# A change to a kernel

A Trainium2 kernel in Tile. Each change is traced through the code before it is run; then its result is given, and at the end why.

## The inputs

From the reference program:

~~~python
kernel_name = 'mk_recurrent_d1_jaxref_r8_b58ba0'
_drawn_inputs = setup_inputs
def setup_inputs(seed: int=0):
    np.random.seed(seed)
    _w = jnp.asarray
    def _L0_attn_setup():
        import jax, jax.numpy as jnp
        import numpy as np
        EMBED_DIM = 256
        NUM_HEADS = 32
        HEAD_DIM = EMBED_DIM // NUM_HEADS
        BATCH = 2
        SEQ_LEN = 256
        key = jax.random.key(seed)
        ks = jax.random.split(key, 5)
        scale = 1.0 / np.sqrt(EMBED_DIM)
        x = jax.random.normal(ks[0], (BATCH, SEQ_LEN, EMBED_DIM), dtype=jnp.float32)
        Wq = jax.random.normal(ks[1], (EMBED_DIM, EMBED_DIM), dtype=jnp.float32) * scale
        Wk = jax.random.normal(ks[2], (EMBED_DIM, EMBED_DIM), dtype=jnp.float32) * scale
        Wv = jax.random.normal(ks[3], (EMBED_DIM, EMBED_DIM), dtype=jnp.float32) * scale
        Wo = jax.random.normal(ks[4], (EMBED_DIM, EMBED_DIM), dtype=jnp.float32) * scale
        return {'x': x, 'Wq': Wq, 'Wk': Wk, 'Wv': Wv, 'Wo': Wo}
    _L0_attn_in = _L0_attn_setup()
    def _L0_ffn_setup():
        import jax, jax.numpy as jnp
        import numpy as np
        N_GROUP = 8
        TOPK_GROUP = 3
        TOP_K = 6
        ROUTED_SCALE = 1.0
        key = jax.random.key(seed)
        ks = jax.random.split(key, 8)
        B, S, H, I, E = (2, 256, 256, 128, 32)
        SI = 2 * I
        s = 0.02
        return {'hidden_states': jax.random.normal(ks[0], (B, S, H), jnp.float32), 'gate_weight': jax.random.normal(ks[1], (E, H), jnp.float32) * s, 'w1': jax.random.normal(ks[2], (E, I, H), jnp.float32) * s, 'w2': jax.random.normal(ks[3], (E, H, I), jnp.float32) * s, 'w3': jax.random.normal(ks[4], (E, I, H), jnp.float32) * s, 'sw1': jax.random.normal(ks[5], (SI, H), jnp.float32) * s, 'sw2': jax.random.normal(ks[6], (H, SI), jnp.float32) * s, 'sw3': jax.random.normal(ks[7], (SI, H), jnp.float32) * s}
    _L0_ffn_in = _L0_ffn_setup()
    _d = {'L0_attn_x': _L0_attn_in['x'], 'L0_attn_Wq': _L0_attn_in['Wq'], 'L0_attn_Wk': _L0_attn_in['Wk'], 'L0_attn_Wv': _L0_attn_in['Wv'], 'L0_attn_Wo': _L0_attn_in['Wo'], 'L0_ffn_gate_weight': _L0_ffn_in['gate_weight'], 'L0_ffn_w1': _L0_ffn_in['w1'], 'L0_ffn_w2': _L0_ffn_in['w2'], 'L0_ffn_w3': _L0_ffn_in['w3'], 'L0_ffn_sw1': _L0_ffn_in['sw1'], 'L0_ffn_sw2': _L0_ffn_in['sw2'], 'L0_ffn_sw3': _L0_ffn_in['sw3']}
    _x0 = _d['L0_attn_x']
    _d['L0_attn_x'] = jax.random.normal(jax.random.fold_in(jax.random.key(seed), 1), (8, 512, 256), dtype=_x0.dtype)
    del _x0
    return _d
def setup_inputs(seed=0):
    import zlib
    import numpy as np
    out = dict(_drawn_inputs(seed))
    spreads = {}
    factors = {'L0_attn_Wq': 7.196,
     'L0_attn_Wk': 7.267,
     'L0_attn_Wv': 7.167,
     'L0_attn_Wo': 7.189,
     'L0_ffn_gate_weight': 8.0,
     'L0_ffn_w1': 8.0,
     'L0_ffn_w2': 8.0,
     'L0_ffn_w3': 8.0,
     'L0_ffn_sw1': 7.606,
     'L0_ffn_sw2': 7.551,
     'L0_ffn_sw3': 7.53}
    for name, (base, spread) in spreads.items():
        noise = np.random.default_rng([zlib.crc32(name.encode()), seed]).standard_normal(out[name].shape)
        drawn = base * np.exp(spread * noise) if base else spread * noise
        out[name] = jnp.asarray(drawn.astype(out[name].dtype))
    for name, factor in factors.items():
        out[name] = (out[name] * factor).astype(out[name].dtype)
    return out
~~~

## The kernel

This version passes the check below.

~~~python
import itertools
import math
from contextlib import ExitStack
import concourse.bass as bass
import concourse.tile as tile
from concourse import mybir
from concourse._compat import with_exitstack
from concourse.bass import ds
from concourse.masks import make_identity
F32 = mybir.dt.float32
F16 = mybir.dt.float16
I32 = mybir.dt.int32
AF = mybir.ActivationFunctionType
ALU = mybir.AluOpType
AX = mybir.AxisListType
PSUM = bass.MemoryType.PSUM
MARKS = {}
PROXY = lambda e: e
def mark(i, label):
    MARKS[i.ins.name] = label
    return i
DRAM = bass.MemoryType.DRAM
P = 128
H = 256
T = 4096
NE = 32
NG = 8
K = 6
GT = 4
NGRP = T // (P * GT)
BLOCKS = [1, 1, 2, 2, 1, 1]
CAPS = [128, 128, 256, 256, 128, 128]
LOW = [48, 48, 128, 128, 48, 48]
SIZE = [128, 256, 256]
BUF = [0, 1, 2, 1, 0, 2]
LIVE = 5
NDVE = 2
PLAN = """
x0 s n0 x1 z0 r0 n1@0 x2 W4@0 z1 r1 n2@0 W8@0 A g0 x3 r2 n3 g1 z2 z3 W20 B u16 L
r3 g2 u16 x4 g3 n4 a0 r4 c0 u2 c0 u2 c0 u2 c0 u2 g4 a1 x5 n5 r5 c1 u2 c1 u2 c1 u2 c1 u2 g5 u16
a2 c2 u2 c2 u2 c2 u2 c2 u2 a3 x6 n6 r6 c3 u2 c3 u2 c3 u2 c3 u2 g6 x7 n7 r7 g7 u16
a4 c4 u2 c4 u2 c4 u2 c4 u2 a5 c5 u2 c5 u2 c5 u2 c5 u2 u99 a6 a7
"""
NGT = 8
BIG = 262144.0
NEG = -1.0e30
LOWEST = -3.0e38
MARK = 3.0e38
WS = 16.0
IWS = 1.0 / 16.0
HS = 1.0 / 256.0
GS = 0.25
SM = 16.0 / math.sqrt(8.0)
TRIPLE = ((0, 0), (0, 1), (1, 0))
@with_exitstack
def moe_attention_kernel(ctx: ExitStack, tc: tile.TileContext, x, gate, wall, sw13, sw2, aw, out):
    nc = tc.nc
    V, A, G, PE, SP = map(PROXY, (nc.vector, nc.scalar, nc.gpsimd, nc.tensor, nc.sync))
    NB = len(BLOCKS)
    first = [sum(BLOCKS[:b]) for b in range(NB)]
    const = ctx.enter_context(tc.tile_pool(name="const", bufs=1))
    dram = ctx.enter_context(tc.tile_pool(name="dram", bufs=1, space=DRAM))
    def ct(shape, dtype, name):
        return const.tile(shape, dtype, tag=name, name=name)
    ident = ct([P, P], F16, "ident")
    tri = ct([P, P], F16, "tri")
    ones = ct([P, P], F16, "ones")
    mhalf = ct([P, 2], F32, "mhalf")
    base = ct([P, NB, NE], F16, "base")
    lim = ct([P, NB, NE], F16, "lim")
    flag = ct([P, NB], F32, "flag")
    gw = ct([P, 2, 2, NE], F16, "gw")
    AW = ct([P, 2, 4, 2, H], F16, "AW")
    Wh = [ct([P, 2, 768], F16, f"W{e}") for e in range(NE)]
    SW = ct([P, 2, 1024], F16, "SW")
    SW2 = ct([P, 2, 512], F16, "SW2")
    wk = ct([P, NGRP, GT, K], F32, "wk")
    gidx = ct([P, NGRP, GT, K], I32, "gidx")
    gdat = ct([P, GT, 16], F32, "gdat")
    edat = ct([P, GT, 34], F32, "edat")
    xs = [dram.tile([NE * n, 512], F16, name=f"xs{i}") for i, n in enumerate(SIZE)]
    xs = [xs[i] for i in BUF]
    ys = [dram.tile([NE * CAPS[b], H], F32, name=f"ys{b}") for b in range(NB)]
    comb = dram.tile([NGRP, P, GT, NE], F32, name="comb")
    psA = ctx.enter_context(tc.tile_pool(name="psA", bufs=2, space=PSUM))
    psY = ctx.enter_context(tc.tile_pool(name="psY", bufs=2, space=PSUM))
    psB = ctx.enter_context(tc.tile_pool(name="psB", bufs=4, space=PSUM))
    def bg(shape, dtype, name):
        return psB.tile(shape, dtype, tag="bg", name=name)
    main = ExitStack()
    moe = main.enter_context(tc.tile_pool(name="moe", bufs=2))
    live = main.enter_context(tc.tile_pool(name="live", bufs=LIVE))
    ep = main.enter_context(tc.tile_pool(name="ep", bufs=2))
    rp = main.enter_context(tc.tile_pool(name="route", bufs=1))
    start = ExitStack()
    wp = start.enter_context(tc.tile_pool(name="start", bufs=3))
    make_identity(nc, ident)
    V.memset(ones, 1.0)
    V.memset(tri, 1.0)
    G.affine_select(out=tri, in_=tri, compare_op=ALU.is_gt, fill=0.0, base=0, pattern=[[1, P]], channel_multiplier=-1)
    V.memset(mhalf, -0.5)
    V.memset(flag, 0.0)
    V.memset(gdat, LOWEST)
    V.memset(edat, LOWEST)
    bi = rp.tile([P, NE], I32, name="bi")
    G.iota(bi, pattern=[[1, NE]], base=0, channel_multiplier=0)
    for b in range(NB):
        V.tensor_scalar(base[:, b, :], bi, CAPS[b] / P, None, ALU.mult)
        V.tensor_scalar(lim[:, b, :], bi, 1.0, float(CAPS[b]), ALU.add, ALU.mult)
    zero = Wh[NE - 1][:, 1, :512]
    V.memset(zero, 0.0)
    def split(hi, lo, src, scale):
        A.activation(hi, src, AF.Copy, scale=scale)
        V.scalar_tensor_tensor(lo, src, scale, hi, ALU.mult, ALU.subtract)
    def zero_rows(b, eng, e0=0):
        n = CAPS[b] - LOW[b]
        v = xs[b][: NE * CAPS[b], :].rearrange("(e r) f -> r e f", e=NE)
        for q in range(e0, NE, 4):
            mark(eng.dma_start(v[LOW[b] :, q : q + 4, :], zero[:n].unsqueeze(1).to_broadcast([n, 4, 512])), f"Z{b}")
    def load_small():
        g32 = wp.tile([P, 2, NE], F32, tag="wst", name="g32")
        SP.dma_start(g32, gate)
        split(gw[:, 0], gw[:, 1], g32, WS)
    XS, xnT, M = {}, {}, {}
    def raw(g):
        return xnT[g].rearrange("p a b -> p (a b)").bitcast(F32).rearrange("p (t h) -> p t h", t=GT)
    def norm(g):
        xsg = ep.tile([P, GT, 512], F16, tag="XS", name=f"XS{g}", bufs=3)
        XS[g] = xsg
        xt = raw(g)
        mv = rp.tile([P, GT, 2], F32, tag="mv", name="mv", bufs=2)
        rs = rp.tile([P, GT], F32, tag="rs", name="rs", bufs=2)
        nb = rp.tile([P, GT], F32, tag="nb", name="nb", bufs=2)
        for h in range(2) if g == 0 else [None]:
            ts = range(GT) if h is None else range(h * 2, h * 2 + 2)
            part = slice(ts[0], ts[-1] + 1)
            for t in ts:
                st = rp.tile([P, 6], F32, tag="st", name="st", bufs=2)
                mark(V.bn_stats(st, xt[:, t, :]), f"N{g}")
                V.bn_aggr(mv[:, t, :], st)
            V.tensor_scalar(rs[:, part], mv[:, part, 1], 1e-5, None, ALU.add)
            if h is None:
                inverse_root(rs)
            else:
                G.tensor_tensor(rs[:, part], rs[:, part], mhalf, ALU.pow)
            V.scalar_tensor_tensor(nb[:, part], mv[:, part, 0], -1.0, rs[:, part], ALU.mult, ALU.mult)
            for t in ts:
                A.activation(xsg[:, t, :H], xt[:, t, :], AF.Identity, bias=nb[:, t : t + 1], scale=rs[:, t : t + 1])
                xn = rp.tile([P, H], F32, tag="xn", name="xn", bufs=2)
                if g < NDVE:
                    V.tensor_scalar(xn, xt[:, t, :], rs[:, t : t + 1], nb[:, t : t + 1], ALU.mult, ALU.add)
                else:
                    A.activation(xn, xt[:, t, :], AF.Identity, bias=nb[:, t : t + 1], scale=rs[:, t : t + 1])
                V.tensor_tensor(xsg[:, t, H:], xn, xsg[:, t, :H], ALU.subtract)
    def inverse_root(v):
        y = rp.tile([P, GT], F32, tag="iy", name="iy")
        a = rp.tile([P, GT], F32, tag="ia", name="ia")
        bits = y.bitcast(I32)
        V.tensor_scalar(bits, v.bitcast(I32), 1, None, ALU.logical_shift_right)
        V.tensor_scalar(bits, bits, -1.0, float(0x5F3759DF), ALU.mult, ALU.add)
        for i in range(3):
            V.tensor_tensor(a, y, y, ALU.mult)
            V.scalar_tensor_tensor(a, a, -0.5, v, ALU.mult, ALU.mult)
            V.scalar_tensor_tensor(v if i == 2 else y, a, 1.5, y, ALU.add, ALU.mult)
    def load_x(g, n):
        xnT[g] = live.tile([P, 4, 512], F16, tag="xnT", name=f"xnT{g}")
        xt = raw(g)
        for t in range(0, GT, n):
            r = (g * GT + t) * P
            mark(SP.dma_start(xt[:, t : t + n, :], x[r : r + n * P, :].rearrange("(t p) h -> p t h", p=P)), f"X{g}")
    SEL = {}
    def route(b, g):
        gi = g - first[b]
        xsg = XS[g]
        for h in range(2):
            tp = bg([P, 4, 256], F16, f"tp{g}_{h}")
            for t in range(2):
                for c in range(4):
                    PE.transpose(tp[:, c, t * P : t * P + P], xsg[:, h * 2 + t, c * P : c * P + P], ident)
            moved = A.copy(xnT[g][:, :, h * 256 : h * 256 + 256], tp)
        lp = bg([P, GT, NE], F32, f"lp{g}")
        for t in range(GT):
            n = 0
            for c in range(2):
                for xh, wh in TRIPLE:
                    PE.matmul(lp[:, t, :], xnT[g][:, xh * 2 + c, t * P : t * P + P], gw[:, wh, c, :], start=(n == 0), stop=(n == 5))
                    n += 1
        V.tensor_reduce(gdat[:, :, :NG], lp.rearrange("p t (g i) -> p t g i", g=NG), AX.X, ALU.max)
        m8 = rp.tile([P, GT, 8], F32, tag="m8", name="m8")
        gsel = rp.tile([P, GT, 16], F32, tag="sel", name="gsel")
        nmx = ep.tile([P, GT], F32, tag="nmx", name="nmx", bufs=LIVE)
        lg = ep.tile([P, GT, NE], F32, tag="lg", name="lg", bufs=LIVE)
        A.copy(lg, lp)
        for t in range(GT):
            V.max(m8[:, t, :], gdat[:, t, :NG])
        V.tensor_scalar(nmx, m8[:, :, 0], -IWS, None, ALU.mult)
        V.memset(m8[:, :, 3:], LOWEST)
        for t in range(GT):
            V.match_replace(gsel[:, t, :], m8[:, t, :], gdat[:, t, :], MARK)
        pen = rp.tile([P, GT, NG], F32, tag="pen", name="pen")
        V.tensor_scalar(pen, gsel[:, :, :NG], 1e38, NEG, ALU.is_lt, ALU.mult)
        V.tensor_tensor(
            edat[:, :, :NE].rearrange("p t (g i) -> p t g i", g=NG),
            lp.rearrange("p t (g i) -> p t g i", g=NG),
            pen.unsqueeze(3).to_broadcast([P, GT, NG, NE // NG]),
            ALU.add,
        )
        e8 = rp.tile([P, GT, 8], F32, tag="e8", name="e8")
        esel = rp.tile([P, GT, 34], F32, tag="sel", name="esel")
        for t in range(GT):
            V.max(e8[:, t, :], edat[:, t, :NE])
        V.memset(e8[:, :, K:], LOWEST)
        for t in range(GT):
            V.match_replace(esel[:, t, :], e8[:, t, :], edat[:, t, :], MARK)
        S = ep.tile([P, GT, NE], F16, tag="S", name=f"S{g}", bufs=LIVE)
        SEL[g] = S
        V.tensor_scalar(S, esel[:, :, :NE], 1e38, None, ALU.is_gt)
        rk = bg([P, GT, NE], F32, f"rk{g}")
        done = [base[:, b, :]] + [SEL[q][:, t, :] for q in range(first[b], g) for t in range(GT)]
        for t in range(GT):
            PE.matmul(rk[:, t, :], tri, S[:, t, :], start=True, stop=False)
            for n, s in enumerate(done):
                PE.matmul(rk[:, t, :], ones, s, start=False, stop=(n == len(done) - 1))
            done.append(S[:, t, :])
        cap = CAPS[b]
        pos = ep.tile([P, GT, NE], F32, tag="pos", name="pos", bufs=LIVE)
        V.scalar_tensor_tensor(pos, rk, 1.0, S, ALU.add, ALU.mult)
        beyond = rp.tile([P, GT, NE], F32, tag="sel", name="beyond")
        V.tensor_tensor(beyond, pos, lim[:, b, :].unsqueeze(1).to_broadcast([P, GT, NE]), ALU.is_gt)
        V.scalar_tensor_tensor(pos, beyond, BIG, pos, ALU.mult, ALU.add)
        p8 = ep.tile([P, GT, 8], F32, tag="p8", name="p8", bufs=LIVE)
        for t in range(GT):
            mark(V.max(p8[:, t, :], pos[:, t, :]), f"R{g}")
        six = ep.tile([P, GT, K], I32, tag="six", name=f"six{g}")
        V.tensor_scalar(six, p8[:, :, :K], -1.0, None, ALU.add)
        ANCHOR[g] = moved.ins, V.tensor_scalar(gidx[:, g], p8[:, :, :K], -1.0, float(NE * cap - 1), ALU.add, ALU.min).ins
        scat = []
        for t in range(GT):
            for k in range(K):
                i = G.indirect_dma_start(
                    out=xs[b][:], out_offset=bass.IndirectOffsetOnAxis(ap=six[:, t, k : k + 1], axis=0),
                    in_=xsg[:, t, :], in_offset=None, bounds_check=NE * cap - 1, oob_is_err=False,
                )
                scat.append(mark(i, f'S{g}'))
        for n, i in enumerate(scat):
            for q in SCAT.setdefault(b, []) + scat[:n]:
                tc.declare_no_dep(i.ins, q.ins, reason="each scatter writes rows of its own")
        SCAT[b] += scat
        if gi == BLOCKS[b] - 1:
            cn = bg([P, NE], F32, f"cn{b}")
            todo = [(SEL[q], t) for q in range(first[b], g + 1) for t in range(GT)]
            for n, (s, t) in enumerate(todo):
                PE.matmul(cn, ones, s[:, t, :], start=(n == 0), stop=(n == len(todo) - 1))
            V.tensor_reduce(flag[:, b : b + 1], cn, AX.X, ALU.max)
            V.tensor_scalar(flag[:, b : b + 1], flag[:, b : b + 1], float(cap), None, ALU.is_gt)
        WEIGH[g] = lg, nmx, S, pos, p8
    def weigh_exp(g, after):
        lg, nmx, S, pos, p8 = WEIGH[g]
        z = rp.tile([P, GT], F32, tag="z", name="z", bufs=2)
        with tc.issue_after(after):
            for t in range(GT):
                A.activation(lg[:, t, :], lg[:, t, :], AF.Exp, bias=nmx[:, t : t + 1], scale=IWS, accum_out=z[:, t : t + 1])
        WEIGH[g] = lg, z, S, pos, p8
    def weigh(g):
        ex, z, S, pos, p8 = WEIGH.pop(g)
        zs = rp.tile([P, GT], F32, tag="zs", name="zs")
        V.tensor_tensor(ex, ex, S, ALU.mult)
        V.tensor_reduce(zs, ex, AX.X, ALU.add)
        V.scalar_tensor_tensor(z, z, 1e-20, zs, ALU.mult, ALU.add)
        V.reciprocal(z, z)
        V.tensor_tensor(ex, ex, z.unsqueeze(2).to_broadcast([P, GT, NE]), ALU.mult)
        SP.dma_start(comb[g], ex)
        for t in range(GT):
            eq = rp.tile([P, K, NE], F32, tag="eq", name="eq")
            V.tensor_tensor(
                eq, pos[:, t, :].unsqueeze(1).to_broadcast([P, K, NE]), p8[:, t, :K].unsqueeze(2).to_broadcast([P, K, NE]), ALU.is_equal
            )
            V.tensor_tensor(eq, eq, ex[:, t, :].unsqueeze(1).to_broadcast([P, K, NE]), ALU.mult)
            V.tensor_reduce(wk[:, g, t, :], eq, AX.X, ALU.add)
    SCAT, WEIGH, ANCHOR = {}, {}, {}
    XL = {}
    WL = {}
    def attention_weights():
        for i in range(4):
            t32 = wp.tile([P, 2, H], F32, tag="wst", name=f"aw{i}")
            SP.dma_start(t32, aw[:, i])
            split(AW[:, 0, i], AW[:, 1, i], t32, 1.0)
    def shared_weights():
        for i in range(2):
            t32 = wp.tile([P, 512], F32, tag="wst", name=f"sw{i}")
            SP.dma_start(t32, sw13[:, i])
            split(SW[:, 0, i * 512 : i * 512 + 512], SW[:, 1, i * 512 : i * 512 + 512], t32, WS)
        t32 = wp.tile([P, 512], F32, tag="wst", name="sw2")
        SP.dma_start(t32, sw2)
        split(SW2[:, 0], SW2[:, 1], t32, WS)
    def expert_weights(e):
        w32 = wp.tile([P, 768], F32, tag="wst", name=f"w{e}")
        WL[e] = mark(SP.dma_start(w32, wall[:, e]), f'W')
        split(Wh[e][:, 0], Wh[e][:, 1], w32, WS)
    def product(dst, lhs, rhs):
        for m in range(2):
            n = 0
            for c in range(2):
                for a, b in TRIPLE:
                    PE.matmul(dst[:, m, :], lhs(a, c, m), rhs(b, c), start=(n == 0), stop=(n == 5))
                    n += 1
    def gram(g):
        M[g] = live.tile([P, 2, 2, H], F16, tag="M", name=f"M{g}")
        xsg = XS[g]
        ps = bg([P, 2, H], F32, f"G{g}")
        for m in range(2):
            n = 0
            for t in range(GT):
                for a, b in TRIPLE:
                    PE.matmul(ps[:, m, :], xsg[:, t, a * H + m * P : a * H + m * P + P], xsg[:, t, b * H : b * H + H], start=(n == 0), stop=(n == 11))
                    n += 1
        split(M[g][:, 0], M[g][:, 1], ps, GS)
    def attention(g):
        gm = M[g]
        def hl(name):
            return ep.tile([P, 2, 2, H], F16, tag="hl", name=name, bufs=1)
        ps = bg([P, 2, H], F32, f"T{g}")
        product(ps, lambda a, c, m: gm[:, a, c, m * P : m * P + P], lambda b, c: AW[:, b, 1, c, :])
        t1 = hl("t1")
        split(t1[:, 0], t1[:, 1], ps, GS)
        ps = bg([P, 2, H], F32, f"S{g}")
        product(ps, lambda a, c, m: AW[:, a, 0, c, m * P : m * P + P], lambda b, c: t1[:, b, c, :])
        mx = rp.tile([P, 2], F32, tag="mx", name="mx")
        mark(V.tensor_reduce(mx, ps, AX.X, ALU.max), f'A{g}')
        V.tensor_scalar(mx, mx, -SM, None, ALU.mult)
        sm = rp.tile([P, 2], F32, tag="sm", name="sm")
        for m in range(2):
            last = A.activation(ps[:, m, :], ps[:, m, :], AF.Exp, bias=mx[:, m : m + 1], scale=SM, accum_out=sm[:, m : m + 1])
        weigh_exp(g, last.ins)
        V.reciprocal(sm, sm)
        am = hl("am")
        for m in range(2):
            A.activation(am[:, 0, m, :], ps[:, m, :], AF.Copy, scale=sm[:, m : m + 1])
            V.scalar_tensor_tensor(am[:, 1, m, :], ps[:, m, :], sm[:, m : m + 1], am[:, 0, m, :], ALU.mult, ALU.subtract)
        ps = bg([P, 2, H], F32, f"U{g}")
        product(ps, lambda a, c, m: am[:, a, c, m * P : m * P + P], lambda b, c: AW[:, b, 3, c, :])
        um = hl("um")
        split(um[:, 0], um[:, 1], ps, 1.0)
        ps = bg([P, 2, H], F32, f"M{g}")
        product(ps, lambda a, c, m: AW[:, a, 2, c, m * P : m * P + P], lambda b, c: um[:, b, c, :])
        split(M[g][:, 0], M[g][:, 1], ps, 1.0)
    def layer1(ps1, ps3, w, xt):
        for m, ps in ((0, ps1), (1, ps3)):
            i = 0
            for c in range(2):
                for a, b in TRIPLE:
                    PE.matmul(ps, w(a, c, m), xt(b, c), start=(i == 0), stop=(i == 5))
                    i += 1
    def gated(pool, ps1, ps3, n, hi, lo, tag, bufs):
        s = pool.tile([P, n], F32, tag=tag, name="s", bufs=bufs)
        A.activation(s, ps1, AF.Silu, scale=IWS)
        h = pool.tile([P, n], F32, tag=tag, name="h", bufs=bufs)
        V.scalar_tensor_tensor(h, ps3, HS, s, ALU.mult, ALU.mult)
        A.copy(hi, h)
        V.tensor_tensor(lo, h, hi, ALU.subtract)
    def unit(b, u):
        cap = CAPS[b]
        ws = [Wh[(u * 256 + j * P) // cap] for j in range(2)]
        rows = slice(u * 256, u * 256 + 256)
        xt = moe.tile([P, 4, 256], F16, tag="xt", name=f"xt{b}_{u}", bufs=3)
        mark(SP.dma_start_transpose(out=xt[:], in_=xs[b][rows, :]), f"T{b}")
        ps = psA.tile([P, 2, 256], F32, tag="a", name=f"a{b}_{u}")
        for o in range(0, 256, cap):
            w = ws[o // P]
            layer1(
                ps[:, 0, o : o + cap], ps[:, 1, o : o + cap],
                lambda a, c, m: w[:, a, c * 256 + m * P : c * 256 + m * P + P],
                lambda a, c: xt[:, a * 2 + c, o : o + cap],
            )
        hh = moe.tile([P, 2, 256], F16, tag="hh", name="hh")
        gated(moe, ps[:, 0, :], ps[:, 1, :], 256, hh[:, 0, :], hh[:, 1, :], "m", 4)
        py = psY.tile([P, 2, H], F32, tag="y", name=f"y{b}_{u}")
        for j in range(2):
            for n, (a, q) in enumerate(TRIPLE):
                PE.matmul(py[:, j, :], hh[:, a, j * P : j * P + P], ws[j][:, q, 512:], start=(n == 0), stop=(n == 2))
        yt = moe.tile([P, 2, H], F32, tag="yt", name="yt")
        mark(A.copy(yt, py), f"Y{b}")
        SP.dma_start(ys[b][rows, :].rearrange("(j p) h -> p j h", p=P), yt)
    def shared(pool, xt, name):
        sh = pool.tile([P, 2, 2, 512], F16, tag="sh", name=f"sh{name}", bufs=1)
        for j in range(2):
            p1 = bg([P, 512], F32, f"s1{name}_{j}")
            p3 = bg([P, 512], F32, f"s3{name}_{j}")
            layer1(p1, p3, lambda a, c, m: SW[:, a, c * 512 + m * 256 + j * P : c * 512 + m * 256 + j * P + P], lambda a, c: xt[:, a * 2 + c, :])
            gated(pool, p1, p3, 512, sh[:, j, 0, :], sh[:, j, 1, :], "g", 2)
        return sh
    def outer(ps, xt, sh, m, t):
        n = 0
        for j in range(2):
            for a, q in TRIPLE:
                PE.matmul(ps[:, 0, :], sh[:, j, a, t * P : t * P + P], SW2[:, q, j * H : j * H + H], start=(n == 0), stop=(n == 5))
                n += 1
        n = 0
        for c in range(2):
            for a, q in TRIPLE:
                PE.matmul(ps[:, 1, :], xt[:, a * 2 + c, t * P : t * P + P], m[:, q, c, :], start=(n == 0), stop=(n == 5))
                n += 1
    def combine(b, g):
        sh = shared(late, xnT[g], f"c{g}")
        for t in range(GT):
            r = (g * GT + t) * P
            xr = late.tile([P, H], F32, tag="xr", name=f"xr{g}_{t}", bufs=3)
            SP.dma_start(xr, x[r : r + P, :])
            gt = []
            for k in range(K):
                gk = late.tile([P, H], F32, tag="gt", name=f"gt{g}_{t}_{k}", bufs=NGT)
                mark(G.indirect_dma_start(
                    out=gk[:], out_offset=None, in_=ys[b][:],
                    in_offset=bass.IndirectOffsetOnAxis(ap=gidx[:, g, t, k : k + 1], axis=0),
                ), f"G{g}")
                gt.append(gk)
            ps = bg([P, 2, H], F32, f"o{g}_{t}")
            outer(ps, xnT[g], sh, M[g], t)
            acc = late.tile([P, H], F32, tag="acc", name="acc", bufs=2)
            prev = ps[:, 0, :]
            for k in range(K):
                V.scalar_tensor_tensor(acc, gt[k], wk[:, g, t, k : k + 1], prev, ALU.mult, ALU.add)
                prev = acc
            finish(acc, ps, xr)
            SP.dma_start(out[r : r + P, :], xr)
            yield
    def finish(acc, ps, xr):
        A.activation(acc, acc, AF.Silu)
        V.tensor_tensor(acc, acc, ps[:, 1, :], ALU.mult)
        V.tensor_tensor(xr, acc, xr, ALU.add)
    of = [b for b in range(NB) for _ in range(BLOCKS[b])]
    work = iter([(b, u) for b in range(NB) for u in range(NE * CAPS[b] // 256)])
    experts = iter(range(NE))
    open_ = {}
    late = None
    def emit(what, n):
        nonlocal late
        if what == "x":
            load_x(n, 1 if n == 0 else 2 if n == 1 else 4)
        elif what == "s":
            load_small()
        elif what == "n":
            norm(n)
        elif what == "z":
            zero_rows(n, SP, NE // 2 if n == 3 else 0)
        elif what == "r":
            route(of[n], n)
        elif what == "k":
            weigh(n)
        elif what == "g":
            gram(n)
        elif what == "a":
            attention(n)
            weigh(n)
        elif what == "W":
            for e in itertools.islice(experts, n):
                expert_weights(e)
        elif what == "A":
            attention_weights()
        elif what == "B":
            shared_weights()
        elif what == "L":
            start.close()
            late = main.enter_context(tc.tile_pool(name="late", bufs=2))
        elif what == "u":
            for b, u in itertools.islice(work, n):
                unit(b, u)
        elif what == "c":
            if n not in open_:
                open_[n] = combine(of[n], n)
            next(open_[n])
    for step in PLAN.split():
        step, _, behind = step.partition("@")
        with ExitStack() as st:
            if behind:
                for i in ANCHOR[int(behind)]:
                    st.enter_context(tc.issue_after(i))
            emit(step[0], int(step[1:] or 0))
    for b, u in work:
        unit(b, u)
    for g in range(NGRP):
        for _ in open_.pop(g, None) or combine(of[g], g):
            pass
    main.close()
_INS = ["x", "gate", "wall", "sw13", "sw2", "aw"]
def kernel(**inputs):
    import numpy as _np
    import concourse.bacc as _bacc
    import concourse.tile as _tile
    from concourse import mybir as _mybir
    from concourse.bass_utils import run_bass_kernel_spmd as _run
    g = {k: _np.asarray(v) for k, v in inputs.items()}
    x = _np.ascontiguousarray(g["L0_attn_x"]).reshape(T, H)
    def chunks(w):
        return w.reshape(2, P, -1).transpose(1, 0, 2)
    gate = chunks(g["L0_ffn_gate_weight"].T)
    w1 = g["L0_ffn_w1"].transpose(2, 0, 1).reshape(2, P, NE, P)
    w3 = g["L0_ffn_w3"].transpose(2, 0, 1).reshape(2, P, NE, P)
    w13 = _np.stack([w1, w3], axis=0).transpose(2, 3, 1, 0, 4).reshape(P, NE, 512)
    w2 = g["L0_ffn_w2"].transpose(2, 0, 1)
    wall = _np.concatenate([w13, w2], axis=2)
    s1, s3 = chunks(g["L0_ffn_sw1"].T), chunks(g["L0_ffn_sw3"].T)
    sw13 = _np.concatenate([s1, s3], axis=2)
    sw2 = chunks(g["L0_ffn_sw2"].T).reshape(P, 512)
    aw = _np.stack([chunks(g["L0_attn_Wq"]), chunks(g["L0_attn_Wk"]), chunks(g["L0_attn_Wv"].T), chunks(g["L0_attn_Wo"])], axis=1)
    data = dict(x=x, gate=gate, wall=wall, sw13=sw13, sw2=sw2, aw=aw)
    nc = _bacc.Bacc("TRN2", target_bir_lowering=False, num_devices=1)
    arrays, args = {}, []
    for name in _INS:
        a = _np.ascontiguousarray(data[name])
        arrays[f"in_{name}"] = a
        args.append(nc.dram_tensor(f"in_{name}", a.shape, _mybir.dt.from_np(a.dtype), kind="ExternalInput").ap())
    o = nc.dram_tensor("out_0", (T, H), F32, kind="ExternalOutput").ap()
    with _tile.TileContext(nc, schedule_with_timeline_sim=True) as tc:
        moe_attention_kernel(tc, *args, o)
    r = _run(nc, [arrays], core_ids=[0])
    return r.results[0]["out_0"].reshape(8, 512, H)
~~~

## The check

Each version is built for the chip and then run in the instruction-level simulator with its race detector on. The run must end, and the outputs must be finite and agree with the reference within bounds. A version can fail by a data race, a semaphore race, a deadlock, NaN or inf, wrong values, a read of memory that it has not written, or a refusal by the build. The simulator fills memory that was never written with NaN and refuses most reads of bytes that still belong to an earlier tile. Tile gives a tile its slot at its first write; tiles of one tag take their slots in the order in which the code first writes them, while other ready work may be reordered; a deadlock over slots is found when the kernel is built.

## Change 1, to the kernel above

~~~diff
--- before.py
+++ after.py
@@ -36,12 +36,15 @@
 LIVE = 5
 NDVE = 2
 PLAN = """
-x0 s n0 x1 z0 r0 n1@0 x2 W4@0 z1 r1 n2@0 W8@0 A g0 x3 r2 n3 g1 z2 z3 W20 B u16 L
-r3 g2 u16 x4 g3 n4 a0 r4 c0 u2 c0 u2 c0 u2 c0 u2 g4 a1 x5 n5 r5 c1 u2 c1 u2 c1 u2 c1 u2 g5 u16
-a2 c2 u2 c2 u2 c2 u2 c2 u2 a3 x6 n6 r6 c3 u2 c3 u2 c3 u2 c3 u2 g6 x7 n7 r7 g7 u16
-a4 c4 u2 c4 u2 c4 u2 c4 u2 a5 c5 u2 c5 u2 c5 u2 c5 u2 u99 a6 a7
+x0 s n0 x1 z0 r0 n1@0 x2 W4@0 z1 r1 n2@0 W8@0 A g0 x3 z2 r2 n3 g1 z3 W20 B u16 L
+r3 g2 u16 x4 g3 n4 a0 k0 r4 c0 u2 c0 u2 c0 u2 c0 u2 g4 a1 k1 x5 n5 r5 c1 u2 c1 u2 c1 u2 c1 u2 g5 u16
+a2 k2 c2 u2 c2 u2 c2 u2 c2 u2 a3 k3 x6 n6 r6 c3 u2 c3 u2 c3 u2 c3 u2 g6 x7 n7 r7 g7 u16
+a4 k4 c4 u2 c4 u2 c4 u2 c4 u2 a5 k5 c5 u2 c5 u2 c5 u2 c5 u2 u99 a6 k6 a7 k7
 """
 NGT = 8
+NSH = 1
+NPA = 2
+NPY = 2
 BIG = 262144.0
 NEG = -1.0e30
 LOWEST = -3.0e38
@@ -82,9 +85,9 @@
     xs = [xs[i] for i in BUF]
     ys = [dram.tile([NE * CAPS[b], H], F32, name=f"ys{b}") for b in range(NB)]
     comb = dram.tile([NGRP, P, GT, NE], F32, name="comb")
-    psA = ctx.enter_context(tc.tile_pool(name="psA", bufs=2, space=PSUM))
-    psY = ctx.enter_context(tc.tile_pool(name="psY", bufs=2, space=PSUM))
-    psB = ctx.enter_context(tc.tile_pool(name="psB", bufs=4, space=PSUM))
+    psA = ctx.enter_context(tc.tile_pool(name="psA", bufs=NPA, space=PSUM))
+    psY = ctx.enter_context(tc.tile_pool(name="psY", bufs=NPY, space=PSUM))
+    psB = ctx.enter_context(tc.tile_pool(name="psB", bufs=8 - NPA - NPY, space=PSUM))
     def bg(shape, dtype, name):
         return psB.tile(shape, dtype, tag="bg", name=name)
     main = ExitStack()
@@ -107,13 +110,14 @@
     for b in range(NB):
         V.tensor_scalar(base[:, b, :], bi, CAPS[b] / P, None, ALU.mult)
         V.tensor_scalar(lim[:, b, :], bi, 1.0, float(CAPS[b]), ALU.add, ALU.mult)
-    zero = Wh[NE - 1][:, 1, :512]
-    V.memset(zero, 0.0)
+    ZERO = Wh[NE - 1][:, 1, :512]
+    V.memset(ZERO, 0.0)
     def split(hi, lo, src, scale):
         A.activation(hi, src, AF.Copy, scale=scale)
         V.scalar_tensor_tensor(lo, src, scale, hi, ALU.mult, ALU.subtract)
     def zero_rows(b, eng, e0=0):
         n = CAPS[b] - LOW[b]
+        zero = ZERO
         v = xs[b][: NE * CAPS[b], :].rearrange("(e r) f -> r e f", e=NE)
         for q in range(e0, NE, 4):
             mark(eng.dma_start(v[LOW[b] :, q : q + 4, :], zero[:n].unsqueeze(1).to_broadcast([n, 4, 512])), f"Z{b}")
@@ -278,7 +282,7 @@
             V.tensor_tensor(eq, eq, ex[:, t, :].unsqueeze(1).to_broadcast([P, K, NE]), ALU.mult)
             V.tensor_reduce(wk[:, g, t, :], eq, AX.X, ALU.add)
     SCAT, WEIGH, ANCHOR = {}, {}, {}
-    XL = {}
+    SH = {}
     WL = {}
     def attention_weights():
         for i in range(4):
@@ -382,7 +386,7 @@
         mark(A.copy(yt, py), f"Y{b}")
         SP.dma_start(ys[b][rows, :].rearrange("(j p) h -> p j h", p=P), yt)
     def shared(pool, xt, name):
-        sh = pool.tile([P, 2, 2, 512], F16, tag="sh", name=f"sh{name}", bufs=1)
+        sh = pool.tile([P, 2, 2, 512], F16, tag="sh", name=f"sh{name}", bufs=NSH)
         for j in range(2):
             p1 = bg([P, 512], F32, f"s1{name}_{j}")
             p3 = bg([P, 512], F32, f"s3{name}_{j}")
@@ -401,7 +405,7 @@
                 PE.matmul(ps[:, 1, :], xt[:, a * 2 + c, t * P : t * P + P], m[:, q, c, :], start=(n == 0), stop=(n == 5))
                 n += 1
     def combine(b, g):
-        sh = shared(late, xnT[g], f"c{g}")
+        sh = SH.get(g) or shared(late, xnT[g], f"c{g}")
         for t in range(GT):
             r = (g * GT + t) * P
             xr = late.tile([P, H], F32, tag="xr", name=f"xr{g}_{t}", bufs=3)
@@ -445,13 +449,14 @@
             zero_rows(n, SP, NE // 2 if n == 3 else 0)
         elif what == "r":
             route(of[n], n)
-        elif what == "k":
-            weigh(n)
         elif what == "g":
             gram(n)
         elif what == "a":
             attention(n)
+        elif what == "k":
             weigh(n)
+        elif what == "h":
+            SH[n] = shared(late, xnT[n], f"c{n}")
         elif what == "W":
             for e in itertools.islice(experts, n):
                 expert_weights(e)
@@ -478,6 +483,9 @@
             emit(step[0], int(step[1:] or 0))
     for b, u in work:
         unit(b, u)
+    for g in list(WEIGH):
+        if len(WEIGH[g][1].shape) and g in WEIGH:
+            weigh(g)
     for g in range(NGRP):
         for _ in open_.pop(g, None) or combine(of[g], g):
             pass
~~~

### Trace

1. The hunks, in order.
 - PLAN: `z2` moves from after `g1` to between `x3` and `r2`. A `kN` follows each `aN`. This touches DRAM buffer `xs[2]`, the SP queue and the order of scatters. New constants `NSH = 1`, `NPA = 2`, `NPY = 2`.
 - PSUM pools: `bufs` become `NPA`, `NPY`, `8 - NPA - NPY`.
 - `zero` becomes `ZERO`, with a local alias in `zero_rows`.
 - `XL = {}` becomes `SH = {}`.
 - `shared`: the `sh` tag takes `bufs=NSH`.
 - `combine`: `SH.get(g) or shared(...)`.
 - `emit`: `a` loses its `weigh(n)`; `k` moves below it; `h` is new.
 - After the unit loop: a sweep over `list(WEIGH)`.

2. The move of `z2`: which bytes? `BLOCKS = [1,1,2,2,1,1]` gives `first = [0,1,2,4,6,7]`, so block 2 holds groups 2 and 3. `BUF[2] = 2`, so its buffer is the third DRAM tile, 32*256 = 8192 rows of 512 F16. `zero_rows(2, SP, 0)` has n = 256 - 128 = 128 and q = 0, 4, ..., 28: eight DMAs, each writing rows 128..255 of four experts. The first trip covers experts 0..3, a middle one (q = 12) experts 12..15, the last experts 28..31. All 32 are covered.
 Earlier these writes came after `r2`'s scatters and would have wiped any group-2 row at position 128 or higher within its expert. Now they precede both `r2` and `r3`, so such a row survives. Contents can only move towards the right ones.

3. Does the source of those zeros still hold zeros at the new point? `ZERO = Wh[NE - 1][:, 1, :512]` is the lo half of `Wh[31]`. Its only later writer is `split` in `expert_weights(31)`. Experts issued before: `W4`, `W8` give 0..11; `W20` gives 12..31 and stands after both `z2` and `z3`. Program order is therefore memset, z0, z1, z2, z3, then the overwrite, and Tile orders the overwrite after the reads of that tile. Inside `zero_rows` the local `zero = ZERO` is assigned before `zero[:n]`, with n = 128 partitions, legal. Closed by `W20` following `z3`.

4. Are the scatters of group 2 ordered after the zeroing? The scatter names `out=xs[b][:]`, the whole tile, so the first of the 24 overlaps all eight zeroing DMAs, and Tile gives it waits. The later ones carry `tc.declare_no_dep(i.ins, q.ins, ...)`. Could a later scatter lose the edge to z2 because it was only inherited through an earlier scatter?
 The declaration lists only `SCAT.setdefault(b, []) + scat[:n]`, never a `Z2` instruction. Suppose the tracker kept only the newest writer. All scatters are then still issued from Pool, and the Trainium skill's DMA page says waits are made by the issuing sequencer before dispatch. Once the first scatter has waited for full completion of the z2 DMAs, the next ones on that sequencer are issued after those bytes landed. That is not an argument from completion order: the wait itself stands before the later issues. It does rest on the first scatter being first on Pool.

5. Group 3 used to be separated from group 2 by z2: r2 scatters, z2, r3 scatters. Now r3's scatters follow r2's with the dependence declared away, so both sets can be in flight together. Do they touch the same row? The row comes from `rk`, the sum of `base`, the `ones` products over `SEL[q]` for q in `range(first[b], g)` and over the earlier tiles of group g itself (`done.append(S[:, t, :])`), and the `tri` product. For g = 3, q = 2 contributes all four tiles of S2, so each expert's positions continue after group 2's count. Rows are distinct. Entries pushed by `BIG` exceed `NE * cap - 1` = 8191 and are dropped by `bounds_check`. The declared reason holds across the two groups.

6. Does the reader of `xs[2]` still see all writers? The transpose for block 2 reads `xs[b][rows, :]`. It previously needed z2 and the r3 scatters directly, and r2's through z2. Now it needs 24 + 24 scatters and, of the eight zero DMAs, the one that covers its expert. `declare_no_dep` covers scatter pairs only, not the transpose. Could a reader be ordered against only the last scatter? Within one group, 24 scatters already have no edges among themselves. Block 3 gives the two-group form too: z3, then r4, then r5, with `SCAT[3]` growing to 48. The line that keeps the access is likely the overlapping read of `xs[b]` itself, from which Tile draws edges to writers. No printed line names the transpose in a `declare_no_dep`.

7. Is every row of `xs[2]` written before the transposes? Rows 128..255 of each expert come from z2. Rows 0..127 come from scatters of 1024 tokens * 6 / 32, a mean of 192 per expert, and counts do not depend on the order of z2. Block 5 reuses the buffer with 4096 rows, all holding old or new finite data. Closed.

8. Could z2's earlier place jam a queue? SP now holds x3, eight z2 DMAs, z3's four (q = 16, 20, 24, 28), then W20. The z2 DMAs need only the memset of `ZERO`; no pool slot is taken and no reader of `xs[2]` exists yet. `route` issues nothing on SP. The r2 scatters wait on z2, which waits on nothing of r2, so there is no cycle. `XS3` takes the slot of `XS0` (bufs=3), released after r0's scatters and `g0`, both earlier. `six2` takes `six0`'s slot, freed by r0's scatters. Closed.

9. z3 keeps its place relative to z2, W20 and r4. It writes experts 16..31 at rows 4096 and up of `xs[1]`, while block 1 uses rows 0..4095. Unchanged.

10. The `k` steps. Formerly `a` ran `attention(n)` then `weigh(n)`. PLAN now has a0 k0, a1 k1, a2 k2, a3 k3, a4 k4, a5 k5, a6 k6, a7 k7, each pair adjacent. `attention` calls `weigh_exp(g, last.ins)`, which replaces `nmx` by `z` in `WEIGH[g]`; `weigh` then pops it. The instruction sequence is identical, with no step between. `wk[:, g]` is written before `c0`..`c5`, and for groups 6 and 7 before the final loop. No plan step carries `@` on these, so no extra edges arise.

11. The sweep: after k7 every entry has been popped, `list(WEIGH)` is empty and the `.shape` test never runs. Nothing is emitted.

12. `SH` is defined in the function body before PLAN runs. No `h` step exists, so `SH.get(g)` is None and the `or` calls `shared` as before, with `late` already set by `L`. `XL` is read nowhere. `NSH` = 1 matches the old `bufs`. PSUM: 2 + 2 + (8 - 2 - 2) = 8 banks, each tile at most 2 KiB per partition ([P,2,256] F32 is 2048 bytes). Identical.

13. Weighing. The only change to emitted instructions is the earlier z2. Its riskiest consequence is two groups' scatters into `xs[2]` with no zeroing between them. That is closed by the `ones` products over `SEL[q]` in `done`, which make their rows disjoint, and by the first scatter's wait on z2. A residual doubt is how the builder tracks writers around `declare_no_dep`. The forecast is a pass.

Verdict before the run: it passes the check (chance of passing: 94 in 100).

### Result

The version passed the check.

## Why change 1 passed

A near version deadlocked:

~~~text
DeadlockException: Deadlock detected!
Tile eq_8023 (needed by I-8024, InstTensorTensor from kernel.py::279) is waiting for a slot of tag 'eq' (without tag= or offset=, a tile's tag is its name) of pool 'route' (bufs=1); all of that tag's slots are held by eq_8019.
Tile z_7970 (needed by I-7971, InstActivation from kernel.py::266) is waiting for a slot of tag 'z' (without tag= or offset=, a tile's tag is its name) of pool 'route' (bufs=2); all of that tag's slots are held by z_5095, z_7300.
[cut]
~~~

From that version to this one:

~~~diff
--- before.py
+++ after.py
@@ -37,13 +37,13 @@
 NDVE = 2
 PLAN = """
-x0 s n0 x1 z0 r0 n1@0 x2 W4@0 z1 r1 n2@0 W8@0 A g0 x3 r2 n3 g1 z2 z3 W20 B u16 L
+x0 s n0 x1 z0 r0 n1@0 x2 W4@0 z1 r1 n2@0 W8@0 A g0 x3 z2 r2 n3 g1 z3 W20 B u16 L
 r3 g2 u16 x4 g3 n4 a0 k0 r4 c0 u2 c0 u2 c0 u2 c0 u2 g4 a1 k1 x5 n5 r5 c1 u2 c1 u2 c1 u2 c1 u2 g5 u16
-a2 c2 u2 c2 u2 c2 u2 c2 u2 a3 k3 x6 n6 r6 c3 u2 c3 u2 c3 u2 c3 u2 g6 x7 n7 r7 g7 u16
-a4 c4 u2 c4 u2 c4 u2 c4 u2 a5 k5 c5 u2 c5 u2 c5 u2 c5 u2 u99 a6 k6 a7 k7
+a2 k2 c2 u2 c2 u2 c2 u2 c2 u2 a3 k3 x6 n6 r6 c3 u2 c3 u2 c3 u2 c3 u2 g6 x7 n7 r7 g7 u16
+a4 k4 c4 u2 c4 u2 c4 u2 c4 u2 a5 k5 c5 u2 c5 u2 c5 u2 c5 u2 u99 a6 k6 a7 k7
 """
 NGT = 8
 NSH = 1
 NPA = 2
-NPY = 1
+NPY = 2
 BIG = 262144.0
 NEG = -1.0e30
~~~

`weigh(n)` no longer runs inside `a`; only the `k` steps, and the sweep after the units for what they leave, release what `weigh_exp` holds. `z` has `bufs=2`, and the `z` of a group stays live until `weigh` has used it. This PLAN puts `k0`..`k7` directly after `a0`..`a7`, so each `z` is used up before the next group's is needed, and `list(WEIGH)` is empty at the sweep. In the kernel before the change, `attention(n)` followed by `weigh(n)` under `a` gave the same protection.

The near version lacks `k2` and `k4`. Groups 2 and 4 would be weighed only in the sweep after the units. By `a5` both slots are taken: the message names `z_5095` and `z_7300` as holders and `z_7970` as waiting, likely groups 2, 4 and 5. `weigh(2)` stands later in the code and needs the single `zs` and `eq` slots after `weigh(5)` has had them, while `weigh(5)` needs group 5's exponentials and so `z_7970`. The `eq_8023` line is likely the same jam seen from `eq` (`bufs=1`). The deciding rule is first writes of one tag in code order; it is the checker's stated rule, while the message shows the held slots.

`c2` and `c4` would also have preceded the writes of their `wk` parts; that fault was not run. The two versions also differ in `NPY` (1 against 2) and in the place of `z2`; the message names neither.

On a chip. No chip run of this version is shown, and a pass in the simulator leaves that open.

The trace in hindsight. The forecast was right. Step 10 decided it, with step 11: each `k` directly follows its `a`, so `weigh` pops the entry at once and the sweep emits nothing. Recounted: 128 zero rows per expert, eight DMAs for z2, 24 scatters per group, 8192 rows, a mean of 192, 8 PSUM banks. Step 10 did not mention `bufs=2` on `z`, the limit that makes the adjacency matter, and step 13 ranked the z2 move as riskiest instead. Steps 4 and 6 leaned on a guess about how the builder tracks writers around `declare_no_dep`; the pass settles that doubt for the simulator only.

To carry over. When a step that consumes pool tiles is split from the step that produces them and placed by a schedule string, count how many produced tiles are still live, not yet consumed, at each producer, its own included, and compare that with the tag's `bufs`, here `z` with 2.
